# A change to a kernel

A Trainium2 kernel in Tile for eight cores. Each change is traced through the code before it is run; then its result is given, and at the end why.

## The reference

~~~python
import numpy as np
import jax
import jax.numpy as jnp
def _softmax(x, axis=-1):
    return jax.nn.softmax(x, axis=axis)
def _gelu(x):
    return jax.nn.gelu(x, approximate=True)
def _silu(x):
    return jax.nn.silu(x)
def _sigmoid(x):
    return jax.nn.sigmoid(x)
def _layernorm(x, axis=-1, eps=1e-05):
    m = jnp.mean(x, axis=axis, keepdims=True)
    v = jnp.var(x, axis=axis, keepdims=True)
    return (x - m) / jnp.sqrt(v + eps)
def _scatter_add(tgt, idx, src, axis=0):
    return tgt.at[idx].add(src)
def _segment_sum(src, seg, n):
    return jax.ops.segment_sum(src, seg, n)
kernel_name = 'mk_cond_resid_d1_seqx_r2_7f8ea8'
def setup_float32(seed: int=0):
    np.random.seed(seed)
    _w = jnp.asarray
    def _rec_inputs():
        import jax
        import jax.numpy as jnp
        _rk = jax.random.key(0)
        x = -5.722e-05 + 0.9998 * jax.random.normal(jax.random.fold_in(_rk, 1), (2, 2048, 512), jnp.float32)
        _lenS = 2048 - jax.random.randint(jax.random.fold_in(_rk, 7), (2,), 0, max(1, 2048 // 4) + 1, jnp.int32)
        _lenS2 = 2048 - jax.random.randint(jax.random.fold_in(_rk, 8), (2,), 0, max(1, 2048 // 4) + 1, jnp.int32)
        cond_1024 = -0.0142567 + 1.00875 * jax.random.normal(jax.random.fold_in(_rk, 11), (2, 512), jnp.float32)
        return (x, cond_1024)
    x, cond_1024 = _rec_inputs()
    def _L0_cond_setup():
        import jax, jax.numpy as jnp
        import numpy as np
        MODEL_DIM = 512
        NUM_HEADS = 16
        HEAD_DIM = MODEL_DIM // NUM_HEADS
        BATCH = 16
        KEY_LEN = 2048
        key = jax.random.key(0)
        ks = jax.random.split(key, 10)
        u = lambda k, shape: jax.random.uniform(k, shape, jnp.float32, -0.5, 0.5)
        return {'hidden_states': jax.random.normal(ks[0], (BATCH, 1, MODEL_DIM), jnp.float32), 'key_value_states': jax.random.normal(ks[1], (BATCH, KEY_LEN, MODEL_DIM), jnp.float32), 'Wq': u(ks[2], (MODEL_DIM, MODEL_DIM)), 'bq': u(ks[3], (MODEL_DIM,)), 'Wk': u(ks[4], (MODEL_DIM, MODEL_DIM)), 'bk': u(ks[5], (MODEL_DIM,)), 'Wv': u(ks[6], (MODEL_DIM, MODEL_DIM)), 'bv': u(ks[7], (MODEL_DIM,)), 'Wo': u(ks[8], (MODEL_DIM, MODEL_DIM)), 'bo': u(ks[9], (MODEL_DIM,))}
    _L0_cond_all = _L0_cond_setup()
    _L0_cond_in = {k: v for k, v in _L0_cond_all.items() if k in ('Wq', 'bq', 'Wk', 'bk', 'Wv', 'bv', 'Wo', 'bo')}
    del _L0_cond_all
    return {'x': x, 'cond_1024': cond_1024, 'L0_cond_Wq': _L0_cond_in['Wq'], 'L0_cond_bq': _L0_cond_in['bq'], 'L0_cond_Wk': _L0_cond_in['Wk'], 'L0_cond_bk': _L0_cond_in['bk'], 'L0_cond_Wv': _L0_cond_in['Wv'], 'L0_cond_bv': _L0_cond_in['bv'], 'L0_cond_Wo': _L0_cond_in['Wo'], 'L0_cond_bo': _L0_cond_in['bo']}
def reference_float32(x, cond_1024, L0_cond_Wq, L0_cond_bq, L0_cond_Wk, L0_cond_bk, L0_cond_Wv, L0_cond_bv, L0_cond_Wo, L0_cond_bo):
    import jax
    import jax.numpy as jnp
    def _L0_cond_ref(hidden_states, key_value_states, Wq, bq, Wk, bk, Wv, bv, Wo, bo):
        import jax, jax.numpy as jnp
        import numpy as np
        MODEL_DIM = 512
        NUM_HEADS = 16
        HEAD_DIM = MODEL_DIM // NUM_HEADS
        BATCH = 16
        KEY_LEN = 2048
        B, K = (key_value_states.shape[0], key_value_states.shape[1])
        H, Dh = (NUM_HEADS, HEAD_DIM)
        q = hidden_states @ Wq.T + bq
        k = key_value_states @ Wk.T + bk
        v = key_value_states @ Wv.T + bv
        q = q.reshape(B, 1, H, Dh).transpose(0, 2, 1, 3)
        k = k.reshape(B, K, H, Dh).transpose(0, 2, 1, 3)
        v = v.reshape(B, K, H, Dh).transpose(0, 2, 1, 3)
        q = q / jnp.sqrt(jnp.asarray(Dh, q.dtype))
        scores = jnp.einsum('bhqd,bhkd->bhqk', q, k)[:, :, 0, :]
        attn = jnp.clip(scores, 0.0, 1.0)
        context = attn[..., None] * v
        context = context.transpose(0, 2, 1, 3).reshape(B, K, H * Dh)
        output = context @ Wo.T + bo
        return output
    x = x + _L0_cond_ref(cond_1024[:, None, :], x, L0_cond_Wq, L0_cond_bq, L0_cond_Wk, L0_cond_bk, L0_cond_Wv, L0_cond_bv, L0_cond_Wo, L0_cond_bo)
    return x
_drawn_inputs = setup_float32
def setup_float32(seed=0):
    import zlib
    import numpy as np
    out = dict(_drawn_inputs(seed))
    spreads = {}
    factors = {'L0_cond_bo': 5.945}
    for name, (base, spread) in spreads.items():
        noise = np.random.default_rng([zlib.crc32(name.encode()), seed]).standard_normal(out[name].shape)
        drawn = base * np.exp(spread * noise) if base else spread * noise
        out[name] = jnp.asarray(drawn.astype(out[name].dtype))
    for name, factor in factors.items():
        out[name] = (out[name] * factor).astype(out[name].dtype)
    return out
def setup_inputs():
    return {k: jnp.asarray(v).astype(jnp.bfloat16) for k, v in setup_float32(0).items()}
def reference(**inputs):
    out = reference_float32(**{k: v.astype(jnp.float32) for k, v in inputs.items()})
    return jax.tree.map(lambda v: v.astype(jnp.bfloat16), out)
~~~

## The kernel

This version passes the check below.

~~~python
import concourse.bass as bass
from concourse import mybir
from concourse.libnrt import (
    PhysicalAddress,
    get_dma_mask_from_physical,
    logical_to_physical_core_id,
)
BF = mybir.dt.bfloat16
F32 = mybir.dt.float32
ALU = mybir.AluOpType
ACTF = mybir.ActivationFunctionType
ENG = mybir.EngineType
PIECES = [(0, 0, 256), (0, 256, 512), (1, 0, 256), (1, 256, 512), (2, 0, 256), (2, 256, 512), (3, 0, 512)]
ORDER = [(0, 0, 1), (0, 1, 2), (0, 4, 6), (0, 2, 4), (0, 6, 8), (1, 0, 1), (1, 1, 6), (1, 6, 8)]
for _k in (2, 3, 4, 5):
    ORDER += [(_k, 0, 2), (_k, 2, 6), (_k, 6, 8)]
ORDER += [(6, 0, 2), (6, 4, 6), (6, 2, 4), (6, 6, 8)]
SEM = {}
for _i, (_k, _lo, _hi) in enumerate(ORDER):
    for _r in range(max(_lo, 1), _hi):
        SEM[_k, _r] = _i
def input_shard_spec():
    q = ("core_b", "hbm")
    return {
        "x": ("core_a", q, None),
        "cond_1024": ("core_a", None),
        "L0_cond_Wq": (q, None),
        "L0_cond_bq": (q,),
        "L0_cond_Wk": (q, None),
        "L0_cond_bk": (q,),
    }
def to_rank0(arm, r=None):
    base = arm.logical - arm.logical % 8
    src = arm.pa.phys if r is None else logical_to_physical_core_id(base + r, arm.node_id_4)
    phys = logical_to_physical_core_id(base, arm.node_id_4)
    mask = get_dma_mask_from_physical(src, phys)
    pa = PhysicalAddress.from_phys(phys, node_id=arm.node_id_4)
    return pa.pnc, arm.pa.rid, mask
def kernel(tc, ins, outs):
    nc = tc.nc
    out = outs[0]
    x, cond = ins["x"], ins["cond_1024"]
    Wq, bq = ins["L0_cond_Wq"], ins["L0_cond_bq"]
    Wk, bk = ins["L0_cond_Wk"], ins["L0_cond_bk"]
    Wv, bv = ins["L0_cond_Wv"], ins["L0_cond_bv"]
    Wo, bo = ins["L0_cond_Wo"], ins["L0_cond_bo"]
    P = 128
    scale = float(1.0 / (32.0 ** 0.5))
    groups = [list(range(8))]
    ov = out.rearrange("b (s p j) o -> p (b s) j o", p=P, j=4)
    with (
        tc.sbuf_pool(name="sb", bufs=1) as sb,
        tc.psum_pool(name="pt", bufs=3) as pt,
        tc.psum_pool(name="ps", bufs=1) as ps,
        tc.psum_pool(name="pv", bufs=2) as pv,
        tc.psum_pool(name="po", bufs=2) as po,
    ):
        def tl(shape, name, dt=BF):
            return sb.tile(shape, dt, name=name)
        cond_s, wq_s, wk_s = tl([P, 512], "cond_s"), tl([P, 512], "wq_s"), tl([P, 512], "wk_s")
        bq_s, bk_s = tl([P, 1], "bq_s"), tl([P, P], "bk_s")
        bo_s, bv_s = tl([P, 512], "bo_s"), tl([P, 4], "bv_s")
        x_s = [tl([P, 1, 512], "x_s0"), tl([P, 1, 512], "x_s1"), tl([P, 2, 512], "x_s2")]
        xr = [x_s[0][:, 0], x_s[1][:, 0], x_s[2][:, 0], x_s[2][:, 1]]
        wvr = [tl([P, 512], f"wv_s{c}") for c in range(4)]
        wor = [tl([P, 512], f"wo_s{o}") for o in range(4)]
        xv = x[0].rearrange("(p j) i -> p j i", j=4)
        wvv = Wv[:, :].rearrange("(p c) i -> p c i", c=4)
        wov = Wo[:, :].rearrange("(o p) c -> p o c", p=P)
        zz = tl([P, 512], "zz")
        ones = tl([P, P], "ones")
        warm = tl([P, 1], "warm")
        ident = tl([P, P], "ident")
        hmask = tl([P, 4, 2], "hmask", F32)
        a_s = tl([P, 5, 8], "a_s")
        a_all = tl([P, 8, 5, 8], "a_all")
        big = tl([P, 8, 4, 512], "big")
        nc.gpsimd.dma_start(out=bq_s[:], in_=bq[:].unsqueeze(1))
        nc.gpsimd.memset(bk_s[:], 0.0)
        nc.gpsimd.dma_start(out=bk_s[:, 0:1], in_=bk[:].unsqueeze(1))
        nc.gpsimd.memset(ident[:], 1.0)
        nc.gpsimd.affine_select(
            out=ident[:], in_=ident[:], compare_op=ALU.is_equal, fill=0.0,
            base=0, pattern=[[-1, P]], channel_multiplier=1,
        )
        nc.gpsimd.dma_start(out=bv_s[:], in_=bv[:].rearrange("(p c) -> p c", c=4))
        with (
            tc.collective(
                replica_groups=groups, shared_outs=[a_all[:], big[:]], sems=len(ORDER) + 1
            ) as cc,
            tc.manual_schedule(engines={ENG.PE, ENG.Activation, ENG.DVE, ENG.SP}),
        ):
            s_at = cc.sems[len(ORDER)]
            nc.vector.memset(zz[:], 0.0)
            nc.vector.memset(ones[:], 1.0)
            nc.vector.memset(warm[:], 0.0)
            nc.vector.memset(hmask[:], 0.0)
            for h in range(4):
                nc.vector.memset(hmask[32 * h:32 * h + 32, h], scale)
            rb = (nc.vector.partition_id() // 4) * 4
            dyn = tl([1, 8], "dyn")
            nc.vector.memset(dyn[:], 0.0)
            nc.vector.memset(dyn[:, bass.ds(rb, 4)], 1.0)
            nc.sync.dma_start(out=cond_s[:], in_=cond[:, :].broadcast_to([P, 512]))
            nc.sync.dma_start(out=wq_s[:], in_=Wq[:, :])
            nc.sync.dma_start(out=wvr[0][:], in_=wvv[:, 0])
            nc.sync.dma_start(out=wk_s[:], in_=Wk[:, :])
            nc.sync.dma_start(out=wvr[1][:], in_=wvv[:, 1])
            nc.sync.dma_start(out=x_s[0][:], in_=xv[:, 0:1])
            nc.sync.dma_start(out=wvr[2][:], in_=wvv[:, 2])
            nc.sync.dma_start(out=wvr[3][:], in_=wvv[:, 3])
            nc.scalar.activation(warm[:], warm[:], ACTF.Identity)
            d = po.tile([P, 512], F32, name="d", tag="o")
            def dummy(n, w=512):
                for _ in range(n):
                    nc.tensor.matmul(d[:, 0:w], zz[:, 0:P], zz[:, 0:w], start=True, stop=True)
            def copy(eng, dst, src):
                if eng == "a":
                    nc.scalar.copy(dst, src)
                else:
                    nc.vector.tensor_copy(dst, src)
            def transposes(dst_sb, blocks, eng):
                t = pt.tile([P, 4, P], BF, name="t", tag="t")
                for k, b in enumerate(blocks):
                    nc.tensor.transpose(t[:, k], b, ident[:])
                copy(eng, dst_sb, t[:])
            wvT = [tl([P, 4, P], f"wvT{c}") for c in range(4)]
            woT = [tl([P, 4, 256], f"woT{h}") for h in range(2)]
            xT = [tl([P, 4, P], f"xT{j}") for j in range(4)]
            V = [tl([P, 4, P], f"V{j}") for j in range(4)]
            attn = [tl([P, P], f"attn{j}") for j in range(4)]
            ctx = [tl([P, 4, P], f"ctx{j}") for j in range(4)]
            def do_xT(j, eng):
                transposes(xT[j][:], [xr[j][:, i * P:(i + 1) * P] for i in range(4)], eng)
            def do_wvT(c, eng):
                transposes(wvT[c][:], [wvr[c][:, i * P:(i + 1) * P] for i in range(4)], eng)
            def do_woT(o, eng):
                b = wor[o].rearrange("p (c f) -> p f c", f=4)
                transposes(woT[o // 2][:, :, (o % 2) * P:(o % 2 + 1) * P], [b[:, c] for c in range(4)], eng)
            vps = {}
            def do_V(j, h):
                vps[j, h] = pv.tile([P, 2, P], F32, name="v", tag="v")
                for c in range(2):
                    for i in range(4):
                        nc.tensor.matmul(
                            vps[j, h][:, c], wvT[2 * h + c][:, i], xT[j][:, i], start=(i == 0), stop=(i == 3)
                        )
            def ev_V(j, h):
                for c in (2 * h, 2 * h + 1):
                    nc.scalar.activation(
                        V[j][:, c], vps[j, h][:, c % 2], ACTF.Identity, bias=bv_s[:, c:c + 1]
                    )
            arep = tl([P, 5, 4, 4, 8], "arep")
            def rep():
                src = a_all[:].bitcast(F32)[:, bass.ds(rb, 4)]
                dst = arep[:].bitcast(F32)
                nc.vector.tensor_copy(
                    dst, src.rearrange("p r i h -> p i r h").unsqueeze(4).broadcast_to([P, 5, 4, 4, 4])
                )
            def do_sc(j):
                sc = ps.tile([P, P], F32, name="sc", tag="ps")
                def lhs(i, np_):
                    return arep[0:np_, i].rearrange("p r h e -> p (r h e)")
                for i in range(4):
                    nc.tensor.matmul(sc[:], lhs(i, P), xT[j][:, i], start=(i == 0), stop=False)
                nc.tensor.matmul(sc[:], lhs(4, P), ones[:], start=False, stop=True)
                nc.vector.tensor_scalar(attn[j][:], sc[:], 0.0, 1.0, op0=ALU.max, op1=ALU.min)
            def do_ctx_direct(j, c):
                nc.vector.scalar_tensor_tensor(
                    out=ctx[j][:, c], in0=vps[j, c // 2][:, c % 2], scalar=bv_s[:, c:c + 1], in1=attn[j][:],
                    op0=ALU.add, op1=ALU.mult,
                )
            def do_ctx(j, a=0, b=4):
                nc.vector.tensor_mul(
                    ctx[j][:, a:b], V[j][:, a:b], attn[j][:].unsqueeze(1).broadcast_to([P, b - a, P])
                )
            ops = {}
            def do_out(j, k, a, b, cs=(0, 1, 2, 3)):
                ops[k] = po.tile([P, 512], F32, name="o_p", tag="o")
                for h in range(a // 256, b // 256):
                    o = ops[k][:, h * 256 - a:(h + 1) * 256 - a]
                    for c in cs:
                        nc.tensor.matmul(o, ctx[j][:, c], woT[h][:, c], start=(c == cs[0]), stop=(c == cs[-1]))
            def do_add(k):
                j, a, b = PIECES[k]
                nc.vector.tensor_add(big[:, 0, j, a:b], ops[k][:, 0:b - a], xb[j][:, a:b])
            xb = {j: tl([P, 512], f"xb{j}") for j in range(4)}
            def do_xb(j):
                nc.vector.tensor_add(xb[j][:], xr[j], bo_s[:])
            dummy(7)
            qtmp, q, qblk = tl([P, 512], "qtmp", F32), tl([P, 1], "q", F32), tl([P, 4, 2], "qblk")
            nc.vector.scalar_tensor_tensor(
                out=qtmp[:], in0=wq_s[:], scalar=1.0, in1=cond_s[:], op0=ALU.mult, op1=ALU.mult,
                accum_out=q[:],
            )
            nc.vector.scalar_tensor_tensor(
                out=qblk[:], in0=bq_s[:].unsqueeze(2).broadcast_to([P, 4, 2]), scalar=q[:], in1=hmask[:],
                op0=ALU.add, op1=ALU.mult,
            )
            a_p = ps.tile([P, 5, 8], F32, name="a_p", tag="ps")
            q8 = qblk[:].rearrange("p h e -> p (h e)")
            do_wvT(0, "a")
            for i in range(4):
                nc.tensor.matmul(a_p[:, i], wk_s[:, i * P:(i + 1) * P], q8, start=True, stop=True)
            nc.tensor.matmul(a_p[:, 4], bk_s[:], q8, start=True, stop=True)
            nc.vector.tensor_copy(wor[0][0:1, 0:1], qblk[0:1, 0, 0:1])
            nc.vector.tensor_copy(a_s[:], a_p[:])
            for o in (0, 1):
                nc.sync.dma_start(out=wor[o][:], in_=wov[:, o])
            nc.sync.dma_start(out=x_s[1][:], in_=xv[:, 1:2])
            nc.sync.dma_start(out=bo_s[:], in_=bo[:].unsqueeze(0).broadcast_to([P, 512]))
            for o in (2, 3):
                nc.sync.dma_start(out=wor[o][:], in_=wov[:, o])
            nc.sync.dma_start(out=x_s[2][:], in_=xv[:, 2:4])
            inc = cc.remote_dma_broadcast_einops(
                a_all[:].rearrange("p r i h -> p r (i h)"), a_s[:].rearrange("p i h -> p (i h)"),
                remote_sem=s_at, repeat="R p f -> S p R f",
            )
            cc.wait_inc(s_at, inc, acquire=[a_all[:]])
            do_wvT(1, "a")
            do_xT(0, "v")
            do_wvT(2, "a")
            do_V(0, 0)
            rep()
            do_wvT(3, "v")
            ev_V(0, 0)
            do_sc(0)
            do_woT(0, "a")
            do_V(0, 1)
            do_woT(1, "a")
            do_ctx(0, 0, 2)
            do_ctx_direct(0, 2)
            do_ctx_direct(0, 3)
            do_xT(1, "a")
            do_xb(0)
            do_out(0, 0, 0, 256)
            do_add(0)
            do_sc(1)
            do_V(1, 0)
            ev_V(1, 0)
            do_woT(2, "v")
            do_woT(3, "v")
            do_V(1, 1)
            do_xb(1)
            do_out(0, 1, 256, 512)
            do_add(1)
            do_ctx(1, 0, 2)
            do_ctx_direct(1, 2)
            do_ctx_direct(1, 3)
            do_xT(2, "a")
            do_out(1, 2, 0, 256)
            do_add(2)
            do_V(2, 0)
            ev_V(2, 0)
            do_out(1, 3, 256, 512)
            do_xb(2)
            do_add(3)
            do_sc(2)
            do_V(2, 1)
            do_ctx(2, 0, 2)
            do_ctx_direct(2, 2)
            do_ctx_direct(2, 3)
            do_xT(3, "a")
            do_sc(3)
            do_out(2, 4, 0, 256)
            do_xb(3)
            do_add(4)
            do_V(3, 0)
            ev_V(3, 0)
            do_out(2, 5, 256, 512)
            do_add(5)
            do_V(3, 1)
            do_ctx(3, 0, 2)
            do_ctx_direct(3, 2)
            do_ctx_direct(3, 3)
            do_out(3, 6, 0, 512)
            do_add(6)
            for arm in tc.SwitchCoreId([ENG.Pool, ENG.SP], n=512):
                r = arm.logical % 8
                if r == 0:
                    for g, (k, lo, hi) in enumerate(ORDER):
                        j, a, b = PIECES[k]
                        if hi > 1:
                            n = sum(bin(to_rank0(arm, t)[2]).count("1") for t in range(max(lo, 1), hi))
                            cc.wait_inc(cc.sems[g], n, acquire=[big[:, max(lo, 1):hi, j, a:b]])
                        nc.sync.dma_start(out=ov[:, lo:hi, j, a:b], in_=big[:, lo:hi, j, a:b])
                else:
                    pnc, rid, mask = to_rank0(arm)
                    for k, (j, a, b) in enumerate(PIECES):
                        cc.remote_dma(
                            big[:, r, j, a:b], big[:, 0, j, a:b], remote_sem=cc.sems[SEM[k, r]],
                            pid=pnc, routing_id=rid, dma_engine_mask=mask,
                        )
~~~

## The check

Each version is built for the chip and then run in the instruction-level simulator with its race detector on. The run must end, and the outputs must be finite and agree with the reference within bounds. A version can fail by a data race, a semaphore race, a deadlock, NaN or inf, wrong values, a read of memory that it has not written, or a refusal by the build. The simulator fills memory that was never written with NaN and refuses most reads of bytes that still belong to an earlier tile. Tile gives a tile its slot at its first write; tiles of one tag take their slots in the order in which the code first writes them, while other ready work may be reordered; a deadlock over slots is found when the kernel is built.

## Change 1, to the kernel above

~~~diff
--- before.py
+++ after.py
@@ -75,10 +75,8 @@
         a_s = tl([P, 5, 8], "a_s")
         a_all = tl([P, 8, 5, 8], "a_all")
         big = tl([P, 8, 4, 512], "big")
-        nc.gpsimd.dma_start(out=bq_s[:], in_=bq[:].unsqueeze(1))
-        nc.gpsimd.memset(bk_s[:], 0.0)
+        nc.gpsimd.memset(ident[:], 1.0)
         nc.gpsimd.dma_start(out=bk_s[:, 0:1], in_=bk[:].unsqueeze(1))
-        nc.gpsimd.memset(ident[:], 1.0)
         nc.gpsimd.affine_select(
             out=ident[:], in_=ident[:], compare_op=ALU.is_equal, fill=0.0,
             base=0, pattern=[[-1, P]], channel_multiplier=1,
@@ -91,6 +89,7 @@
             tc.manual_schedule(engines={ENG.PE, ENG.Activation, ENG.DVE, ENG.SP}),
         ):
             s_at = cc.sems[len(ORDER)]
+            nc.vector.memset(bk_s[:], 0.0)
             nc.vector.memset(zz[:], 0.0)
             nc.vector.memset(ones[:], 1.0)
             nc.vector.memset(warm[:], 0.0)
@@ -103,10 +102,11 @@
             nc.vector.memset(dyn[:, bass.ds(rb, 4)], 1.0)
             nc.sync.dma_start(out=cond_s[:], in_=cond[:, :].broadcast_to([P, 512]))
             nc.sync.dma_start(out=wq_s[:], in_=Wq[:, :])
+            nc.sync.dma_start(out=bq_s[:], in_=bq[:].unsqueeze(1))
+            nc.sync.dma_start(out=wk_s[:], in_=Wk[:, :])
             nc.sync.dma_start(out=wvr[0][:], in_=wvv[:, 0])
-            nc.sync.dma_start(out=wk_s[:], in_=Wk[:, :])
+            nc.sync.dma_start(out=x_s[0][:], in_=xv[:, 0:1])
             nc.sync.dma_start(out=wvr[1][:], in_=wvv[:, 1])
-            nc.sync.dma_start(out=x_s[0][:], in_=xv[:, 0:1])
             nc.sync.dma_start(out=wvr[2][:], in_=wvv[:, 2])
             nc.sync.dma_start(out=wvr[3][:], in_=wvv[:, 3])
             nc.scalar.activation(warm[:], warm[:], ACTF.Identity)
@@ -199,7 +199,6 @@
             )
             a_p = ps.tile([P, 5, 8], F32, name="a_p", tag="ps")
             q8 = qblk[:].rearrange("p h e -> p (h e)")
-            do_wvT(0, "a")
             for i in range(4):
                 nc.tensor.matmul(a_p[:, i], wk_s[:, i * P:(i + 1) * P], q8, start=True, stop=True)
             nc.tensor.matmul(a_p[:, 4], bk_s[:], q8, start=True, stop=True)
@@ -208,24 +207,25 @@
             for o in (0, 1):
                 nc.sync.dma_start(out=wor[o][:], in_=wov[:, o])
             nc.sync.dma_start(out=x_s[1][:], in_=xv[:, 1:2])
+            nc.sync.dma_start(out=wor[2][:], in_=wov[:, 2])
             nc.sync.dma_start(out=bo_s[:], in_=bo[:].unsqueeze(0).broadcast_to([P, 512]))
-            for o in (2, 3):
-                nc.sync.dma_start(out=wor[o][:], in_=wov[:, o])
+            nc.sync.dma_start(out=wor[3][:], in_=wov[:, 3])
             nc.sync.dma_start(out=x_s[2][:], in_=xv[:, 2:4])
             inc = cc.remote_dma_broadcast_einops(
                 a_all[:].rearrange("p r i h -> p r (i h)"), a_s[:].rearrange("p i h -> p (i h)"),
                 remote_sem=s_at, repeat="R p f -> S p R f",
             )
             cc.wait_inc(s_at, inc, acquire=[a_all[:]])
+            do_wvT(0, "a")
+            do_xT(0, "v")
             do_wvT(1, "a")
-            do_xT(0, "v")
-            do_wvT(2, "a")
+            do_wvT(2, "v")
+            rep()
             do_V(0, 0)
-            rep()
-            do_wvT(3, "v")
+            do_wvT(3, "a")
+            do_sc(0)
             ev_V(0, 0)
-            do_sc(0)
-            do_woT(0, "a")
+            do_woT(0, "v")
             do_V(0, 1)
             do_woT(1, "a")
             do_ctx(0, 0, 2)
~~~

### Trace

1. The hunks, in order.
   - Hunk 1 (Pool preamble): the `bq_s` load and `nc.gpsimd.memset(bk_s[:], 0.0)` leave. `memset(ident)` now precedes the load of `bk_s[:, 0:1]`.
   - Hunk 2: `nc.vector.memset(bk_s[:], 0.0)` becomes the first DVE instruction inside the collective block. It touches all of `bk_s`, [128, 128] bf16.
   - Hunk 3 (SP loads): `bq_s` is loaded on SP after `wq_s`. `wk_s`, `wvr[0]`, `x_s[0]` and `wvr[1]` change places.
   - Hunk 4: `do_wvT(0, "a")` leaves the q/a section (tag `t`, PE, Activation).
   - Hunk 5: the loads of `wor[2]`, `bo_s` and `wor[3]` swap order. After the wait on `s_at` the order of transposes, `rep`, `do_V`, `do_sc` and `ev_V` changes, as do the engines that evacuate `wvT2`, `wvT3` and `woT0`.

2. `ident`. The order is now `memset(ident)`, the DMA into `bk_s[:, 0:1]`, then `affine_select` on `ident`. The DMA touches other bytes. The write of 1.0 and the select remain in program order on tracked tiles, and both run on Pool with each core on its own partitions. The first reader is `do_wvT(0)`, through `nc.tensor.transpose(t[:, k], b, ident[:])`, later in the code. `ident` holds the identity.

3. `bk_s`. Which write is last? In the earlier version the code order was memset on Pool, then `dma_start(out=bk_s[:, 0:1], in_=bk...)`, then the matmul read. In the new version the DMA stands in the preamble before `with (tc.collective(...` and the DVE memset of the whole tile stands inside that block, after it. Both writes cover column 0: 128 partitions, 2 bytes each.

4. Could the two writes of step 3 be unordered, which would be a race? The tile `bk_s` is an ordinary pool tile, and both accesses are traced by Tile, which derives write-after-write dependencies from the order in which the code issues them. The memset therefore waits for the DMA's completion and then runs. The order is fixed, and it is DMA first and zero second. No later line writes `bk_s`.

5. What the reader then sees: `nc.tensor.matmul(a_p[:, 4], bk_s[:], q8, start=True, stop=True)` computes `bk_s.T @ q8`. With the right data, row 0 of `a_p[:, 4]` is the sum over this core's 128 rows of `bk[p] * q8[p, :]`, and rows 1 to 127 are 0. With column 0 zeroed, row 0 is also 0. Every byte of `bk_s` is written, so nothing is NaN and nothing is uninitialised.

6. How far the zero travels. `a_s` copies `a_p`; the broadcast carries it to all cores in `a_all`; `rep()` spreads it into `arep[:, 4]`; `do_sc` adds it with `nc.tensor.matmul(sc[:], lhs(4, P), ones[:], start=False, stop=True)`. That term is exactly `q . bk / sqrt(32)` for each head. The scores on every core lack it, for all 16 heads.

7. Is the missing term large enough to matter? The reference has `k = key_value_states @ Wk.T + bk` with `bk` uniform on (-0.5, 0.5), standard deviation 0.29. An entry of q is a sum of 512 products of a unit normal and such a uniform, so its deviation is about 6.5. The missing term has deviation about sqrt(32) * 6.5 * 0.29 / 5.66, near 1.9. The full score has deviation about 42, and the clip to [0, 1] leaves mostly 0s and 1s.

8. Continuing: a shift of around 1.9 moves the score across the unit-wide clip window for around 1 to 3 percent of (position, head) pairs, and each such pair changes its attention by up to 1. One head contributes about sqrt(32) * 6.5 * 0.29, near 10, to each output element. Over 16 heads a root mean square error of around 4 arises against outputs of around 30, thus above 10 percent. bf16 rounding of `a` shifts a score by only about 0.1, so this is far above rounding noise. The bounds of the check are not printed.

9. `bq_s` on SP. The load precedes its reader, `in0=bq_s[:].unsqueeze(2).broadcast_to([P, 4, 2])`, in code order, and its shape [128, 1] is unchanged. The issuing engine does not alter the data.

10. The SP reorderings. `wk_s`, `wvr[0]`, `x_s[0]`, `wvr[1]`, `wor[2]`, `bo_s` and `wor[3]` are each loaded exactly once, before their first reader. `wor[0]` is still touched first by the DVE copy of `qblk[0:1, 0, 0:1]` and then loaded over it; that order is unchanged.

11. Tag `t`, three slots. First writes now run wvT0, xT0, wvT1, wvT2, wvT3, woT0, woT1. wvT2 needs a slot freed by the Activation copy of wvT0 or wvT1 or by the DVE copy of xT0. wvT3, woT0 and woT1 each need one more freed slot; the copies of wvT0, xT0, wvT1 and wvT2 free four in all, the last being the DVE copy that precedes `rep()`. Does DVE block on PE in a circle? DVE runs the xT0 copy, the wvT2 copy, `rep`, the clip of sc(0), then the woT0 copy; PE runs V(0,0), wvT3, sc(0), woT0 in that direction. `rep` waits only for `a_all`, whose increments come from `a_s`, written earlier on every core. The chain has no cycle.

12. Tag `ps`, one slot: `a_p` is read by the `a_s` copy before `do_sc(0)`. Tag `v`, two slots: V(0,0) and V(0,1) as before; V(1,0) needs V(0,0), which `ev_V(0, 0)` frees. `do_V(0, 0)` reads wvT0, wvT1 and xT0; `do_V(0, 1)` reads wvT2 and wvT3; all are written earlier. PSUM evacuation moves only between Activation and DVE, both of which can read PSUM.

13. Semaphores: `s_at`, its `inc` and `sems[g]` keep their waits and increments; `PIECES` and `ORDER` are untouched.

14. Weighing. The schedule changes close. The moved memset erases the `bk` column on every schedule, deterministically and without a race, and the output stays finite. The forecast is wrong values, with the size of the tolerance as the only doubt.

Verdict before the run: it gives wrong values (chance of passing: 5 in 100).

### Result

The version gave wrong values.

~~~text
AssertionError: relative error 1.429585e-01 > 2e-2
assert 0.1429585493648194 < 0.02
~~~

## Trying a fix

Steps 3 to 6 found it: the DVE memset of `bk_s`, ordered after the load of column 0, erases `bk`, giving relative error 1.429585e-01 against 2e-2. A repair must zero first and load second; traced ahead of the Pool load, the memset can stay on DVE.

~~~diff
--- before.py
+++ after.py
@@ -76,4 +76,5 @@
         a_all = tl([P, 8, 5, 8], "a_all")
         big = tl([P, 8, 4, 512], "big")
+        nc.vector.memset(bk_s[:], 0.0)
         nc.gpsimd.memset(ident[:], 1.0)
         nc.gpsimd.dma_start(out=bk_s[:, 0:1], in_=bk[:].unsqueeze(1))
@@ -90,5 +91,4 @@
         ):
             s_at = cc.sems[len(ORDER)]
-            nc.vector.memset(bk_s[:], 0.0)
             nc.vector.memset(zz[:], 0.0)
             nc.vector.memset(ones[:], 1.0)
~~~

Tile now makes the load of `bk_s[:, 0:1]` wait for the DVE memset, so `bk` survives in column 0 and zeros fill the rest when the matmul reads the tile. The memset itself waits for nothing, so no circle arises. No tile, slot or semaphore count changes. The remaining risk is a second fault in the new order of transposes and evacuations, which the wrong values could have hidden. Chance of passing: 93 in 100.

The patched version passed the check.

The pass confirms that `bk` reaches the matmul once the fill precedes the load; the patched version was not run on a chip. The patch cures the fault and keeps the memset on DVE, giving up its place in the manually scheduled block. "A repair must zero first and load second" is too strict: in the code, filling only `bk_s[:, 1:P]` would also spare column 0. No other hunk was tested alone.

## Why change 1 failed

The deciding rule comes from the code and Tile's tracking: of two ordered writes to the same bytes, the later one wins. Before the change `nc.gpsimd.memset(bk_s[:], 0.0)` stood ahead of the load, so column 0 kept `bk`. A chip would get the same wrong scores from the failing version, because the dependency fixes the order (not run).

The trace in hindsight. Steps 3 to 6 decided it and hold. Step 8's "around 4" against "around 30" is about 0.13, which is near the reported relative error. Step 1 is inexact on the last loads: only `wor[2]` and `bo_s` swap, and `wor[3]` still follows both, which decides nothing. The pool-tag chains for `t`, `ps` and `v` recount as written, and so does step 5's row 0.

The result settles step 8's open bound (2e-2) and step 4's question, since no race was reported. The closed schedule changes are supported too: the patched version differs from the failing one only in the place of the `bk_s` memset, and it passed with the other changes together. The spread figures in steps 7 and 8 were estimates from the input distributions.

To carry over. When an initialising memset moves to another engine or into a later block, check in code order that every load into bytes that it fills still comes after it; tracked ordering will faithfully keep a fill that erases the data.
